# A change to a kernel

A Trainium2 kernel in Tile for eight cores. Each change is traced through the code before it is run; then its result is given, and at the end why.

## The inputs

From the reference program:

~~~python
kernel_name = 'mk_early_fusion_d1_tok_img1024_r4_28f49a'
~~~

The reference program's inputs, by name, type and shape, before any split over the cores:

~~~text
x: bfloat16 [8, 1024, 256, 4]
txt: bfloat16 [8, 32, 256]
L0_tok_conv_w: bfloat16 [1024, 4]
L0_tok_conv_b: bfloat16 [1024]
L0_tok_read: bfloat16 [4]
L0_attn_Wq: bfloat16 [256, 256]
L0_attn_bq: bfloat16 [256]
L0_attn_Wk: bfloat16 [256, 256]
L0_attn_bk: bfloat16 [256]
L0_attn_Wv: bfloat16 [256, 256]
L0_attn_bv: bfloat16 [256]
L0_attn_Wo: bfloat16 [256, 256]
L0_attn_bo: bfloat16 [256]
L0_attn_m: bfloat16 [16]
L0_ffn_Wg: bfloat16 [8, 256]
L0_ffn_W1: bfloat16 [8, 256, 1024]
L0_ffn_b1: bfloat16 [8, 1024]
L0_ffn_W2: bfloat16 [8, 1024, 256]
L0_ffn_b2: bfloat16 [8, 256]
~~~

## The kernel

This version passes the check below.

~~~python
import numpy as np
import ml_dtypes
import concourse.bass as bass
import concourse.tile as tile
from concourse import mybir
from concourse.libnrt import (
    TRN2_NUM_CORES_PER_NODE,
    PhysicalAddress,
    get_dma_mask_from_physical,
    logical_to_physical_core_id,
)
from concourse.kernels.custom_comms.operand import DstId, remote_transfer
BF = mybir.dt.bfloat16
F32 = mybir.dt.float32
F16 = mybir.dt.float16
U16 = mybir.dt.uint16
U32 = mybir.dt.uint32
I32 = mybir.dt.int32
A = mybir.AluOpType
AF = mybir.ActivationFunctionType
AX = mybir.AxisListType
ET = mybir.EngineType
CAP = 320
CAPS = 336
YN = 1104 + CAPS
CAPG = 2218.0
NE = 8
GROUPS = [list(range(0, 4)), list(range(4, 9))]
NODE = TRN2_NUM_CORES_PER_NODE
def input_shard_spec():
    b = ("core_a", "core_b", "hbm")
    return {"x": (b, None, None, None), "txt": (b, None, None)}
def rank0_sends(node_id_4):
    phys = [logical_to_physical_core_id(lg, node_id_4, trn_type="TRN2") for lg in range(NODE)]
    progs = {}
    for lg, ps in enumerate(phys):
        dst = phys[lg - lg % 8]
        progs[ps] = (lg % 8, dst, get_dma_mask_from_physical(ps, dst))
    return tuple(progs[p] for p in range(NODE))
def kernel(tc, ins, outs):
    nc = tc.nc
    V, S_, G, T = nc.vector, nc.scalar, nc.gpsimd, nc.tensor
    out = outs[0]
    ins = {k: v[tuple(slice(None) for _ in v.shape)] for k, v in ins.items()}
    p = np.arange(128)
    cbh = {}
    parts = []
    def add(name, a):
        cbh[name] = (sum(q.shape[1] for q in parts), a.shape[1])
        parts.append(np.asarray(a, np.float32))
    add("ident", np.eye(128))
    add("mask32", (p[:, None] // 4 == np.arange(32)[None]))
    add("m4", (p[:, None] % 4 == np.arange(4)[None]))
    na0 = sum(q.shape[1] for q in parts)
    add("blk16", (p[:, None] // 16 == p[None] // 16))
    add("tri", (p[:, None] < p[None]))
    add("ones", np.ones((128, 128)))
    add("ecaps", np.tile(CAPS * np.arange(8.0), (128, 1)))
    cb_np = np.concatenate(parts, 1).astype(ml_dtypes.bfloat16)
    cbl = dict(cbh)
    cbh.clear()
    parts.clear()
    add("iota16", np.tile(np.arange(16.0), (128, 1)))
    add("iota8", np.tile(np.arange(8.0), (128, 1)))
    add("rsel", (p[:, None] % 16 == p[None] % 16))
    add("m8", (p[:, None] // 16 == np.arange(8)[None]))
    add("tokid", (p[:, None] + 128.0 * np.arange(5)[None]) * ((p[:, None] < 32) | (np.arange(5)[None] < 4)))
    add("lt8", np.tile((np.arange(8)[None] < np.arange(8)[:, None]).reshape(1, 64), (128, 1)))
    add("ones1", np.ones((128, 128)))
    cf_np = np.concatenate(parts, 1).astype(np.float32)
    cfl = dict(cbh)
    ch_np = np.tile(16.0 * np.arange(NE * CAPS // 16), (128, 1)).astype(np.float16)
    ch_d = nc.inline_tensor(ch_np, name="ch")
    cb_d = nc.inline_tensor(cb_np, name="cb")
    cf_d = nc.inline_tensor(cf_np, name="cf")
    same = rank0_sends(0) == rank0_sends(1)
    inc_all = sum(bin(m).count("1") for r, d, m in rank0_sends(0)[:8] if r != 0)
    from contextlib import ExitStack
    with ExitStack() as st:
        cst = st.enter_context(tc.sbuf_pool(name="cst", bufs=1))
        wk = st.enter_context(tc.sbuf_pool(name="wk", bufs=2))
        pa = tc.sbuf_pool(name="pa", bufs=1)
        pa_ = pa.__enter__()
        xd = ins["x"].rearrange("b t d v -> (b t) (d v)").rearrange("(i p) c -> p i c", p=128)
        xall = pa_.tile([128, 8, 1024], BF, name="xall")
        zw = cst.tile([128, 512], BF, name="zw")
        V.memset(zw[:], 0.0)
        cb = cst.tile([128, cb_np.shape[1]], BF, name="cb")
        cvs = pa_.tile([8, 640], BF, name="cvs")
        iota16a = cst.tile([128, NE * CAPS // 16], F16, name="iota16a")
        rd = pa_.tile([128, 4], BF, name="rd")
        cf = cst.tile([128, cf_np.shape[1]], F32, name="cf")
        wqkv = pa_.tile([128, 2, 768], BF, name="wqkv")
        wo = cst.tile([128, 2, 256], BF, name="wo")
        brow = cst.tile([1, 1024], BF, name="brow")
        onesr = cst.tile([1, 512], BF, name="onesr")
        mrow = cst.tile([128, 16], BF, name="mrow")
        stg = pa_.tile([98, 128], BF, name="stg")
        txt = pa_.tile([32, 256], BF, name="txt")
        w1 = cst.tile([128, NE, 2, 1024], BF, name="w1")
        w2 = cst.tile([128, NE, 8, 256], BF, name="w2")
        S_.dma_start(cvs[:, 0:512], ins["L0_tok_conv_w"].rearrange("(k p) j -> k (p j)", k=8))
        S_.dma_start(cb[:, 0:na0], cb_d[:, 0:na0])
        G.dma_start(rd[:], ins["L0_tok_read"].partition_broadcast(128))
        for i in (0, 1):
            nc.sync.dma_start(xall[:, i, :], xd[:, i, :])
        S_.dma_start(cvs[:, 512:640], ins["L0_tok_conv_b"].rearrange("(k p) -> k p", k=8))
        G.dma_start(txt[:], ins["txt"].rearrange("b t d -> (b t) d"))
        G.dma_start(mrow[:], ins["L0_attn_m"].partition_broadcast(128))
        G.dma_start(cb[:, na0:], cb_d[:, na0:])
        G.dma_start(cf[:], cf_d[:])
        G.dma_start(iota16a[:], ch_d[:])
        nc.sync.dma_start(xall[:, 2:4, :], xd[:, 2:4, :])
        for j, n in enumerate(("L0_attn_Wk", "L0_attn_Wv", "L0_attn_Wq")):
            nc.sync.dma_start(wqkv[:, :, j * 256 : (j + 1) * 256], ins[n].rearrange("(c p) f -> p c f", p=128))
        for i in (4, 6):
            nc.sync.dma_start(xall[:, i : i + 2, :], xd[:, i : i + 2, :])
        for j, n in enumerate(("L0_attn_bk", "L0_attn_bv", "L0_attn_bo", "L0_attn_bq")):
            nc.sync.dma_start(brow[:, j * 256 : (j + 1) * 256], ins[n].unsqueeze(0))
        nc.sync.dma_start(wo[:], ins["L0_attn_Wo"].rearrange("(c p) f -> p c f", p=128))
        nc.sync.dma_start(stg[0:64, :], ins["L0_ffn_b1"].rearrange("e (m p) -> (e m) p", p=128))
        nc.sync.dma_start(stg[64:80, :], ins["L0_ffn_b2"].rearrange("e (m p) -> (e m) p", p=128))
        nc.sync.dma_start(stg[80:82, :], ins["L0_attn_bq"].rearrange("(m p) -> m p", p=128))
        nc.sync.dma_start(stg[82:98, :], ins["L0_ffn_Wg"].rearrange("e (m p) -> (e m) p", p=128))
        for e in range(NE):
            nc.sync.dma_start(w1[:, e], ins["L0_ffn_W1"][e].rearrange("(c p) h -> p c h", p=128))
            nc.sync.dma_start(w2[:, e], ins["L0_ffn_W2"][e].rearrange("(m p) d -> p m d", p=128))
        V.memset(onesr[:], 1.0)
        def cbs(n):
            o, w = cbl[n]
            return cb[:, o : o + w]
        def cfs(n):
            o, w = cfl[n]
            return cf[:, o : o + w]
        ident = cbs("ident")
        ones = cbs("ones")
        h = cst.tile([128, 9, 256], F32, name="h")
        h2 = h
        hnT = pa_.tile([128, 2, 1056], BF, name="hnT")
        qhT = cst.tile([128, 2, 1056], BF, name="qhT")
        recv = cst.tile([128, 7, 9, 256], BF, name="recv")
        xT = pa_.tile([128, 8, 1028], BF, name="xT")
        V.memset(xT[:, :, 0:4], 0.0)
        psA = tc.psum_pool(name="psA", bufs=1)
        pp = psA.__enter__()
        st.enter_context(tc.manual_schedule())
        kvb = pp.tile([128, 512], F32, name="kvb")
        kvacc = kvb[:, 0:256].rearrange("p (a b) -> p a b", a=2)
        def warm(n, N=512):
            for _ in range(n):
                T.matmul(kvb[:, 0:N], lhsT=zw[:, 0:128], rhs=zw[:, 0:N], start=True, stop=True)
        warm(10)
        cvp = pp.tile([128, 5, 8], BF, tag="misc", name="misc", bufs=1)
        for j in range(5):
            src = cvs[:, 0:512].rearrange("k (p j) -> k p j", j=4)[:, :, j] if j < 4 else cvs[:, 512:640]
            T.transpose(cvp[:, j, :], src, ident[0:8, 0:8])
        rp = cst.tile([128, 4], F32, name="rp")
        V.tensor_tensor(rp[:], rd[:], cbs("m4"), op=A.mult)
        readp = cst.tile([128, 1], F32, name="readp")
        V.tensor_reduce(readp[:], rp[:], axis=AX.X, op=A.add)
        cwr = pa_.tile([128, 8, 4], F32, name="cwr")
        V.tensor_scalar(cwr[:], cvp[:, 0:4, :].rearrange("p j k -> p k j"), readp[:], None, op0=A.mult)
        Sm = pa_.tile([128, 32, 32], BF, name="Sm")
        for q, eng in ((0, V), (1, G)):
            eng.tensor_tensor(
                Sm[:, q * 16 : q * 16 + 16, :],
                cbs("mask32").unsqueeze(1).to_broadcast([128, 16, 32]),
                cwr[:, q * 4 : q * 4 + 4, :].rearrange("p k j -> p (k j)").unsqueeze(2).to_broadcast([128, 16, 32]),
                op=A.mult,
            )
        warm(12)
        cbT = cst.tile([128, 8], BF, name="cbT")
        V.tensor_copy(cbT[:], cvp[:, 4, :])
        mrd = pa_.tile([128, 32], BF, name="mrd")
        V.tensor_scalar(mrd[:], cbs("mask32"), readp[:], None, op0=A.mult)
        hbp = pp.tile([128, 256], F32, tag="hp", name="hp", bufs=2)
        for k in range(8):
            T.matmul(hbp[:, k * 32 : k * 32 + 32], lhsT=cbT[:, k : k + 1].to_broadcast([128, 128]), rhs=mrd[:], start=True, stop=True)
        hb = pa_.tile([128, 256], F32, name="hb")
        V.tensor_copy(hb[:], hbp[:])
        cvals = cst.tile([128, 6], F32, name="cvals")
        for j, v in enumerate((float(np.e), 1056.0, -0.5, 1e-5, 1e-30)):
            V.memset(cvals[:, j : j + 1], v)
        ec, c1056, cmh, ceps, ctiny = (cvals[:, j : j + 1] for j in range(5))
        mm = cst.tile([128, 2, 8], F32, name="mm")
        V.tensor_tensor(mm[:], mrow[:].rearrange("p (a b) -> p a b", a=2), cfs("m8").unsqueeze(1).to_broadcast([128, 2, 8]), op=A.mult)
        sc = cst.tile([128, 2], F32, name="sc")
        V.tensor_reduce(sc[:], mm[:], axis=AX.X, op=A.add)
        V.tensor_scalar(sc[:], sc[:], -1.0, 80.0, op0=A.mult, op1=A.min)
        G.tensor_tensor(sc[:], ec.to_broadcast([128, 2]), sc[:], op=A.pow)
        V.tensor_scalar(sc[:], sc[:], 1.0, None, op0=A.add)
        V.reciprocal(sc[:], sc[:])
        V.tensor_scalar(sc[:], sc[:], -1.0, None, op0=A.mult)
        G.tensor_tensor(sc[:], c1056.to_broadcast([128, 2]), sc[:], op=A.pow)
        rep16 = cst.tile([16, 128], F16, name="rep16")
        V.tensor_copy(rep16[:], cfs("rsel")[0:16, :])
        def layernorm(src, dst, P, act, eng):
            bs = wk.tile([128, 6], F32, name="bs", bufs=4)
            V.bn_stats(bs[0:P, :], src)
            mv = wk.tile([128, 2], F32, name="mv", bufs=4)
            V.bn_aggr(mv[0:P, :], bs[0:P, :])
            rs = wk.tile([128, 1], F32, name="rs", bufs=4)
            if act:
                S_.activation(rs[0:P, :], mv[0:P, 1:2], AF.Abs_reciprocal_sqrt, bias=ceps[0:P])
            else:
                V.tensor_scalar(rs[0:P, :], mv[0:P, 1:2], 1e-5, None, op0=A.add)
                G.tensor_tensor(rs[0:P, :], rs[0:P, :], cmh[0:P], op=A.pow)
            if eng is S_:
                nm = wk.tile([128, 1], F32, name="nm", bufs=4)
                V.scalar_tensor_tensor(nm[0:P, :], mv[0:P, 0:1], -1.0, rs[0:P, :], op0=A.mult, op1=A.mult)
                S_.activation(dst, src, AF.Identity, bias=nm[0:P, :], scale=rs[0:P, :])
            else:
                eng.tensor_scalar(dst, src, mv[0:P, 0:1], rs[0:P, :], op0=A.subtract, op1=A.mult)
        G.memset(recv[:].rearrange("p a b c -> p (a b c)").bitcast(U32), 0)
        dact = cst.tile([128, 1], F32, name="dact")
        T.matmul(kvb[:, 0:256], lhsT=zw[0:1, 0:128], rhs=zw[0:1, 0:256], start=True, stop=False, skip_group_check=True)
        G.tensor_copy(h[0:32, 8, :], txt[:])
        def late_prep():
            stp = pp.tile([128, 98], BF, tag="misc", name="misc", bufs=1)
            T.transpose(stp[:], stg[:], ident[0:98, 0:98])
            bT = cst.tile([128, 82], F32, name="bT")
            V.tensor_copy(bT[:], stp[:, 0:82])
            wgT = cst.tile([128, 8, 2], BF, name="wgT")
            V.tensor_copy(wgT[:].rearrange("p e c -> p (e c)"), stp[:, 82:98])
            return bT, wgT
        def tile_a(i):
            P = 128 if i < 8 else 32
            t0 = i * 128
            if i < 8:
                tp = pp.tile([128, 8, 128], BF, tag="tp", name="tp", bufs=2)
                for k in range(8):
                    T.transpose(tp[:, k, :], xall[:, i, k * 128 : k * 128 + 128], ident)
                S_.activation(xT[:, 0:4, 3 + t0 : 131 + t0], tp[:, 0:4, :], AF.Copy)
                V.tensor_copy(xT[:, 4:8, 3 + t0 : 131 + t0], tp[:, 4:8, :])
                yield
                hp = pp.tile([128, 256], F32, tag="hp", name="hp", bufs=2)
                for k in range(8):
                    for j in range(4):
                        T.matmul(hp[:, k * 32 : k * 32 + 32], lhsT=xT[:, k, t0 + j : t0 + j + 128], rhs=Sm[:, k * 4 + j, :], start=j == 0, stop=j == 3)
                V.tensor_tensor(h[:, i, :], hp[:], hb[:], op=A.add)
            else:
                G.tensor_copy(h[0:32, 8, :], txt[:])
            hn = wk.tile([128, 256], BF, name="hn")
            layernorm(h[0:P, i, :], hn[0:P, :], P, True, G if i < 6 else V)
            yield
            tp = pp.tile([128, 2, 128], BF, tag="misc", name="misc", bufs=1)
            for c in range(2):
                T.transpose(tp[:, c, 0:P], hn[0:P, c * 128 : c * 128 + 128], ident[0:P, 0:P])
            S_.activation(hnT[:, :, t0 : t0 + P], tp[:, :, 0:P], AF.Copy)
            yield
            kv = pp.tile([128, 512], F32, tag="kv", name="kv", bufs=2)
            T.matmul(kv[0:P, :], lhsT=ones[0:1, 0:P], rhs=brow[:, 0:512], start=True, stop=False)
            for c in range(2):
                T.matmul(kv[0:P, :], lhsT=hnT[:, c, t0 : t0 + P], rhs=wqkv[:, c, 0:512], start=False, stop=c == 1)
            sq = pa_.tile([128, 256], BF, name="sq", bufs=2)
            S_.activation(sq[0:P, :], kv[0:P, 0:256], AF.Square)
            ssq = wk.tile([128, 16], F32, name="ssq")
            V.tensor_reduce(ssq[0:P, :], sq[0:P, :].rearrange("p (a b) -> p a b", b=16), axis=AX.X, op=A.add)
            inv = wk.tile([128, 16], F32, name="inv")
            V.tensor_scalar(ssq[0:P, :], ssq[0:P, :], 1e-24, None, op0=A.max)
            S_.activation(inv[0:P, :], ssq[0:P, :], AF.Abs_reciprocal_sqrt)
            vv = pa_.tile([128, 256], BF, name="vv", bufs=2)
            S_.activation(vv[0:P, :], kv[0:P, 256:512], AF.Copy)
            yield
            kh = pa_.tile([128, 256], BF, name="kh", bufs=2)
            V.tensor_tensor(
                kh[0:P, :].rearrange("p (a b) -> p a b", b=16),
                kv[0:P, 0:256].rearrange("p (a b) -> p a b", b=16),
                inv[0:P, :].unsqueeze(2).to_broadcast([P, 16, 16]),
                op=A.mult,
            )
            yield
            for c in range(2):
                T.matmul(kvacc[:, c, :], lhsT=vv[0:P, c * 128 : c * 128 + 128], rhs=kh[0:P, c * 128 : c * 128 + 128],
                         start=False, stop=i == 7 and c == 1, skip_group_check=True)
        def q_block(t0, N):
            for f in range(2):
                qp = pp.tile([128, 512], F32, tag="tp", name="qp", bufs=2)
                T.matmul(qp[:, 0:N], lhsT=brow[:, 768 + f * 128 : 896 + f * 128], rhs=onesr[:, 0:N], start=True, stop=False)
                for c in range(2):
                    T.matmul(qp[:, 0:N], lhsT=wqkv[:, c, 512 + f * 128 : 640 + f * 128], rhs=hnT[:, c, t0 : t0 + N], start=False, stop=c == 1)
                sq = pa_.tile([128, 512], BF, name="sqq", bufs=2)
                S_.activation(sq[:, 0:N], qp[:, 0:N], AF.Square)
                yield
                sp = pp.tile([128, 512], F32, tag="hp", name="sp", bufs=2)
                T.matmul(sp[:, 0:N], lhsT=cbs("blk16"), rhs=sq[:, 0:N], start=True, stop=True)
                iv = pa_.tile([128, 512], F32, name="iv", bufs=2)
                S_.activation(iv[:, 0:N], sp[:, 0:N], AF.Abs_reciprocal_sqrt, bias=ctiny)
                V.scalar_tensor_tensor(qhT[:, f, t0 : t0 + N], iv[:, 0:N], 1e12, qp[:, 0:N], op0=A.min, op1=A.mult)
                yield
        def prep_gen():
            yield
            yield
            yield
            prep["bT"], prep["wgT"] = late_prep()
        prep = {}
        chains = [(0, tile_a(8), 0)] if False else []
        starts = [(i, tile_a(i)) for i in range(8)]
        starts.append((2, tile_a(8)))
        starts.append((9, q_block(0, 512)))
        starts.append((11, q_block(512, 512)))
        starts.append((12, q_block(1024, 32)))
        starts.append((5, prep_gen()))
        starts.sort(key=lambda t: t[0])
        live, tick = [], 0
        while starts or live:
            while starts and starts[0][0] <= tick:
                live.append(starts.pop(0)[1])
            for gen in list(live):
                try:
                    next(gen)
                except StopIteration:
                    live.remove(gen)
            tick += 1
        bT, wgT = prep["bT"], prep["wgT"]
        b1T, b2T = bT[:, 0:64], bT[:, 64:80]
        kvm = pa_.tile([128, 2, 128], BF, name="kvm")
        for c in range(2):
            V.scalar_tensor_tensor(kvm[:, c, :], kvacc[:, c, :], sc[:, c : c + 1], cbs("blk16"), op0=A.mult, op1=A.mult)
        M = cst.tile([128, 2, 256], BF, name="M")
        for c in range(2):
            mp = pp.tile([128, 256], F32, tag="hp", name="hp", bufs=2)
            T.matmul(mp[:], lhsT=kvm[:, c, :], rhs=wo[:, c, :], start=True, stop=True)
            V.tensor_copy(M[:, c, :], mp[:])
        psA.__exit__(None, None, None)
        pa.__exit__(None, None, None)
        pd = st.enter_context(tc.sbuf_pool(name="pd", bufs=1, reuse_waits="tile"))
        ps = st.enter_context(tc.psum_pool(name="psB", bufs=1, reuse_waits="tile"))
        cnt_all = cst.tile([1, 8, 16], F32, name="cnt_all")
        cc = st.enter_context(tc.collective(replica_groups=[list(range(8))], shared_outs=[recv[:], cnt_all[:]], sems=3))
        ys = []
        yps = []
        for k in range(2):
            y = pd.tile([128, YN], U32, name=f"y{k}")
            G.memset(y[:], 0)
            ys.append(y)
            yp = ps.tile([128, 512], F32, name=f"yp{k}")
            T.matmul(yp[:], lhsT=zw[0:1, 0:128], rhs=zw[0:1, 0:512], start=True, stop=True)
            yps.append(yp)
        def misc(shape, dt):
            return ps.tile(shape, dt, tag="misc", name="misc", bufs=2)
        def group(g):
            tiles = GROUPS[g]
            nt = len(tiles)
            ntok = sum(128 if i < 8 else 32 for i in tiles)
            d = dict(g=g, tiles=tiles, nt=nt, ntok=ntok, nb=2 * nt)
            hn2T = pd.tile([128, 576], U32, tag="hn2T", name="hn2T", bufs=2)
            mk = lambda n, shape, dt: d.__setitem__(n, pd.tile(shape, dt, name=f"{n}{g}"))
            d["hn2T"] = hn2T
            mk("lg", [128, nt, 8], F32)
            mk("mx", [128, nt, 8], F32)
            mk("ix", [128, nt, 8], U32)
            mk("oh", [128, 2, nt + 1, 8], BF)
            mk("idx", [128, NE * CAPS // 16 + 2], U16)
            mk("cidx", [128, 2 * nt * 8 + 8], U16)
            G.memset(d["oh"][:, :, nt, :], 0.0)
            G.memset(d["idx"][:, NE * CAPS // 16 :], 0)
            G.memset(d["cidx"][:, 2 * nt * 8 :], 0)
            if 8 in tiles:
                G.memset(d["lg"][:, nt - 1, :], 0.0)
                G.memset(d["mx"][:, nt - 1, :], 0.0)
                G.memset(d["ix"][:, nt - 1, :], 1000)
            return d
        def tile_b(d, ti):
            i = d["tiles"][ti]
            hb16 = d["hn2T"][:].bitcast(BF).rearrange("p (t c) -> p t c", c=2)
            lg, mx, ix = d["lg"], d["mx"], d["ix"]
            P = 128 if i < 8 else 32
            t0 = i * 128
            ap = misc([128, 256], F32)
            T.matmul(ap[0:P, :], lhsT=ones[0:1, 0:P], rhs=brow[:, 512:768], start=True, stop=False)
            for c in range(2):
                T.matmul(ap[0:P, :], lhsT=qhT[:, c, t0 : t0 + P], rhs=M[:, c, :], start=False, stop=c == 1)
            V.tensor_tensor(h2[0:P, i, :], ap[0:P, :], h[0:P, i, :], op=A.add)
            hn = wk.tile([128, 256], BF, name="hn")
            layernorm(h2[0:P, i, :], hn[0:P, :], P, True, S_ if ti % 2 else V)
            yield
            tp = misc([128, 2, 128], BF)
            for c in range(2):
                T.transpose(tp[:, c, 0:P], hn[0:P, c * 128 : c * 128 + 128], ident[0:P, 0:P])
            S_.activation(hb16[:, ti * 128 : ti * 128 + P, :], tp[:, :, 0:P].rearrange("p c t -> p t c"), AF.Copy)
            yield
            lp = misc([128, 8], F32)
            for c in range(2):
                T.matmul(lp[0:P, :], lhsT=hb16[:, ti * 128 : ti * 128 + P, c], rhs=wgT[:, :, c], start=c == 0, stop=c == 1)
            V.tensor_copy(lg[0:P, ti, :], lp[0:P, :])
            V.max(mx[0:P, ti, :], lg[0:P, ti, :])
            V.max_index(ix[0:P, ti, :], mx[0:P, ti, :], lg[0:P, ti, :])
        def phase_c(d):
            g, nt, nb = d["g"], d["nt"], d["nb"]
            n2 = nb + 2
            lg, mx, oh = d["lg"], d["mx"], d["oh"]
            pt = lambda shape, dt, n: pd.tile(shape, dt, name=f"{n}{g}")
            bc4 = lambda ap, k: ap.unsqueeze(1).unsqueeze(1).to_broadcast([128, 2, nt, k])
            ei = pt([128, 2, nt], F32, "ei")
            V.tensor_copy(ei[:], d["ix"][:, :, 0:2].rearrange("p i c -> p c i"))
            V.tensor_tensor(oh[:, :, 0:nt, :], bc4(cfs("iota8"), 8), ei[:].unsqueeze(3).to_broadcast([128, 2, nt, 8]), op=A.is_equal)
            yield
            ohf = oh[:].rearrange("p c i e -> p (c i) e")
            pq = misc([128, n2, 8], F32)
            T.matmul(pq[:].rearrange("p b e -> p (b e)"), lhsT=cbs("tri"), rhs=ohf.rearrange("p b e -> p (b e)"), start=True, stop=False, skip_group_check=True)
            real = [b for b in range(n2) if b % (nt + 1) != nt]
            for b in real:
                T.matmul(pq[:, b + 1 :, :], lhsT=ones, rhs=ohf[:, b, :].unsqueeze(1).to_broadcast([128, n2 - 1 - b, 8]), start=False, stop=False, skip_group_check=True)
            for c in range(2):
                T.matmul(pq[:, c * (nt + 1) : c * (nt + 1) + nt, :], lhsT=ones[0:1, :], rhs=cbs("ecaps")[0:1, :].unsqueeze(1).to_broadcast([1, nt, 8]),
                         start=False, stop=c == 1, skip_group_check=True)
            ecap = pt([128, 2, nt], F32, "ecap")
            V.tensor_scalar(ecap[:], ei[:], float(CAPS), float(CAP), op0=A.mult, op1=A.add)
            yield
            sel = pt([128, n2, 8], F32, "sel")
            V.tensor_tensor(sel[:], pq[:], ohf, op=A.mult)
            psel = pt([128, 2, nt + 1], F32, "psel")
            V.tensor_reduce(psel[:].rearrange("p c i -> p (c i)"), sel[:], axis=AX.X, op=A.add)
            sraw = psel[:, :, 0:nt]
            sli = pt([128, 2, nt], I32, "sli")
            V.tensor_tensor(sli[:], sraw, ecap[:], op=A.min)
            lo = pt([128, 2, nt], I32, "lo")
            V.tensor_scalar(lo[:], sli[:], 15, None, op0=A.bitwise_and)
            hi = pt([128, 2, nt], F32, "hi")
            V.tensor_tensor(hi[:], sli[:], lo[:], op=A.subtract)
            ohb = pt([128, 2, nt, 16], F16, "ohb")
            V.tensor_tensor(ohb[:], bc4(cfs("iota16"), 16), lo[:].unsqueeze(3).to_broadcast([128, 2, nt, 16]), op=A.is_equal)
            V.tensor_tensor(ohb[:], ohb[:], cfs("tokid")[:, 0:nt].unsqueeze(1).unsqueeze(3).to_broadcast([128, 2, nt, 16]), op=A.mult)
            na = NE * CAPS // 16
            ohas = []
            for b in range(nb):
                oha = pd.tile([128, na], F16, tag="oha", name="oha", bufs=10)
                (G if b % 4 == 3 else V).tensor_scalar(oha[:], iota16a[:], hi[:, b // nt, b % nt : b % nt + 1], None, op0=A.is_equal)
                ohas.append(oha)
            pos = pt([128, n2, 8], F32, "pos")
            V.tensor_copy(pos[:], pq[:])
            ne = pt([128, 8], I32, "ne")
            V.tensor_scalar(ne[:], pos[:, n2 - 1, :], 1.0, float(CAP), op0=A.max, op1=A.min)
            yield
            ip = misc([16, na], F32)
            for b in range(nb):
                T.matmul(ip[:], lhsT=ohb[:, b // nt, b % nt, :], rhs=ohas[b][:], start=b == 0, stop=b == nb - 1)
            i16 = pt([16, na], F16, "i16")
            S_.activation(i16[:], ip[:], AF.Copy)
            yield
            ip2 = misc([128, na], F32)
            T.matmul(ip2[:], lhsT=rep16[:], rhs=i16[:], start=True, stop=True)
            idx = d["idx"]
            V.tensor_scalar(idx[:, 0:na], ip2[:], float(d["ntok"] - 1), None, op0=A.min)
            xs = pd.tile([128, NE * CAPS], U32, tag="xs", name="xs", bufs=2)
            for k in range(4):
                a0 = k * 2 * CAPS // 16
                G.indirect_copy(xs[:, k * 2 * CAPS : (k + 1) * 2 * CAPS], d["hn2T"][:, 0 : d["ntok"]], idx[:, a0 : a0 + 2 * CAPS // 16 + 1], True)
            d.update(xs=xs, pos=pos, ne=ne)
            yield
            olt = pt([128, 2, nt, 8], BF, "olt")
            V.tensor_tensor(olt[:], ei[:].unsqueeze(3).to_broadcast([128, 2, nt, 8]), bc4(cfs("iota8"), 8), op=A.is_lt)
            yield
            of = misc([128, 8], F32)
            for b in range(nb):
                T.matmul(of[:], lhsT=ones, rhs=olt[:, b // nt, b % nt, :], start=b == 0, stop=b == nb - 1)
            off = pt([128, 8], I32, "off")
            V.tensor_copy(off[:], of[:])
            d["off"] = off
            offd = pt([128, 8], F32, "offd")
            V.tensor_tensor(offd[:], of[:], cbs("ecaps"), op=A.subtract)
            yield
            e2 = pt([128, nt, 9], F32, "e2")
            V.tensor_tensor(e2[:, :, 0:8], lg[:], mx[:, :, 0:1].to_broadcast([128, nt, 8]), op=A.subtract)
            V.tensor_tensor(e2[:, :, 8], mx[:, :, 1], mx[:, :, 0], op=A.subtract)
            th = pt([128, nt, 9], F32, "th")
            S_.activation(th[:], e2[:], AF.Tanh, scale=0.5)
            dn = pt([128, nt, 9], F32, "dn")
            V.tensor_scalar(dn[:], th[:], -1.0, 1.0, op0=A.mult, op1=A.add)
            V.reciprocal(dn[:], dn[:])
            V.scalar_tensor_tensor(th[:], th[:], 1.0, dn[:], op0=A.add, op1=A.mult)
            z = pt([128, nt], F32, "z")
            V.tensor_reduce(z[:], th[:, :, 0:8], axis=AX.X, op=A.add)
            gt = pt([128, 2, nt], F32, "gt")
            V.reciprocal(gt[:, 0, :], z[:])
            V.tensor_tensor(gt[:, 1, :], gt[:, 0, :], th[:, :, 8], op=A.mult)
            yield
            p2 = pt([128, 2, nt], F32, "p2")
            V.scalar_tensor_tensor(p2[:], ei[:], -float(CAPS), sraw, op0=A.mult, op1=A.add)
            ov = pt([128, 2, nt], F32, "ov")
            V.tensor_scalar(ov[:], p2[:], float(CAP), 1e6, op0=A.is_ge, op1=A.mult)
            osel = pt([128, 2, nt, 8], F32, "osel")
            V.tensor_tensor(osel[:], oh[:, :, 0:nt, :], bc4(offd[:], 8), op=A.mult)
            cs = pt([128, 2, nt], F32, "cs")
            V.tensor_reduce(cs[:], osel[:], axis=AX.X, op=A.add)
            V.tensor_tensor(cs[:], cs[:], sraw, op=A.add)
            yield
            rsx = pt([128, nb, 8], F32, "rsx")
            V.tensor_tensor(rsx[:], cfs("m8").unsqueeze(1).to_broadcast([128, nb, 8]),
                            cs[:].rearrange("p c i -> p (c i)").unsqueeze(2).to_broadcast([128, nb, 8]), op=A.mult)
            yield
            cp = misc([128, nb * 8], F32)
            T.matmul(cp[:], lhsT=cfs("rsel"), rhs=rsx[:].rearrange("p b a -> p (b a)"), start=True, stop=True)
            V.tensor_scalar(d["cidx"][:, 0 : nb * 8], cp[:], 1103.0, None, op0=A.min)
            d.update(p2=p2, gt=gt, ov=ov)
        def drops(ds):
            tots = []
            for d in ds:
                nt = d["nt"]
                tots.append((d["pos"][:, nt, :], d["pos"][:, 2 * nt + 1, :]))
            (a0, a), (b0, b) = tots
            cnt = cst.tile([128, 2, 8], F32, name="cnt")
            g1 = cst.tile([128, 8], F32, name="g1c1")
            V.tensor_tensor(g1[:], a, a0, op=A.subtract)
            g2 = cst.tile([128, 8], F32, name="g2c1")
            V.tensor_tensor(g2[:], b, b0, op=A.subtract)
            V.tensor_tensor(cnt[:, 0, :], a0, b0, op=A.add)
            V.tensor_tensor(cnt[:, 1, :], g1[:], g2[:], op=A.add)
            inc = cc.remote_dma_broadcast_einops(cnt_all[:], cnt[0:1].rearrange("p c e -> p (c e)"), remote_sem=cc.sems[0], repeat="R p f -> S p R f")
            cc.wait_inc(cc.sems[0], inc, acquire=[cnt_all[:]])
            for _ in range(14):
                yield
            cps = misc([128, 128], F32)
            T.matmul(cps[:], lhsT=cfs("ones1")[0:1, :], rhs=cnt_all[:].rearrange("p r f -> p (r f)"), start=True, stop=True)
            ca = cst.tile([128, 8, 2, 8], F32, name="ca")
            V.tensor_copy(ca[:].rearrange("p r c e -> p (r c e)"), cps[:])
            yield
            pid = V.partition_id()
            ltm = cst.tile([128, 8], F32, name="ltm")
            V.tensor_copy(ltm[:], cfs("lt8")[:, bass.ds(pid * 8, 8)])
            cm = cst.tile([128, 8, 2, 8], F32, name="cm")
            V.tensor_tensor(cm[:].rearrange("p r c e -> p r (c e)"), ca[:].rearrange("p r c e -> p r (c e)"), ltm[:].unsqueeze(2).to_broadcast([128, 8, 16]), op=A.mult)
            base = cst.tile([128, 2, 8], F32, name="base")
            V.tensor_reduce(base[:].rearrange("p c e -> p (c e)"), cm[:].rearrange("p r c e -> p (c e) r"), axis=AX.X, op=A.add)
            t0 = cst.tile([128, 8], F32, name="tall0")
            V.tensor_reduce(t0[:], ca[:, :, 0, :].rearrange("p r e -> p e r"), axis=AX.X, op=A.add)
            V.tensor_tensor(base[:, 1, :], base[:, 1, :], t0[:], op=A.add)
            yield
            for k, d in enumerate(ds):
                nt = d["nt"]
                adj = cst.tile([128, 2, 8], F32, name=f"adj{k}")
                V.tensor_tensor(adj[:, 1, :], base[:, 1, :], (a0, b0)[k], op=A.subtract)
                if k == 0:
                    V.tensor_copy(adj[:, 0, :], base[:, 0, :])
                else:
                    V.tensor_tensor(adj[:, 0, :], base[:, 0, :], a0, op=A.add)
                    V.tensor_tensor(adj[:, 1, :], adj[:, 1, :], g1[:], op=A.add)
                sl = cst.tile([128, 2, nt, 8], F32, name=f"sl{k}")
                V.tensor_tensor(sl[:], d["oh"][:, :, 0:nt, :], adj[:].unsqueeze(2).to_broadcast([128, 2, nt, 8]), op=A.mult)
                rk = cst.tile([128, 2, nt], F32, name=f"rk{k}")
                V.tensor_reduce(rk[:], sl[:], axis=AX.X, op=A.add)
                V.tensor_tensor(rk[:], rk[:], d["p2"][:], op=A.add)
                V.tensor_tensor(rk[:], rk[:], d["ov"][:], op=A.add)
                V.scalar_tensor_tensor(d["gt"][:], rk[:], CAPG, d["gt"][:], op0=A.is_lt, op1=A.mult)
                yield
        def ffn(d):
            g = d["g"]
            xs = d["xs"][:].bitcast(BF).rearrange("p (s c) -> p s c", c=2)
            yb = ys[g][:].bitcast(BF).rearrange("p (s c) -> p s c", c=2)
            def load_width(e):
                sl = d["ne"][0:1, e : e + 1]
                j = e % 4
                rp_ = T.value_load(sl, min_val=1, max_val=CAP)
                P1, P2 = T.shape_register(2 * j), T.shape_register(2 * j + 1)
                T.move_shape([P1, P2], [[(1, rp_)], [(2, rp_)]])
                ra = S_.value_load(sl, min_val=1, max_val=CAP)
                A1 = S_.shape_register(j)
                S_.move_shape([A1], [[(1, ra)]])
                return P1, P2, A1
            def f2(pv, dc):
                e, hT, (P1, P2, A1) = pv
                yp = yps[dc]
                for m in range(8):
                    T.matmul(yp[:, 0:CAP].shape_from_register(P1), lhsT=w2[:, e, m, dc * 128 : dc * 128 + 128], rhs=hT[:, m, :].shape_from_register(P1), start=m == 0, stop=m == 7)
                if dc == 0:
                    d["ro"] = V.value_load(d["off"][0:1, e : e + 1], min_val=0, max_val=1088)
                V.tensor_scalar(yb[:, bass.ds(d["ro"], CAP), dc], yp[:, 0:CAP], b2T[:, 2 * e + dc : 2 * e + dc + 1], None, op0=A.add)
            prev = None
            for e in range(NE):
                R = load_width(e)
                P1, P2, A1 = R
                hT = pd.tile([128, 8, CAP], BF, tag="hT", name="hT", bufs=2)
                for m in range(8):
                    acc = ps.tile([128, 512], F32, tag="acc", name="acc", bufs=4)
                    for c in range(2):
                        T.matmul(acc[:, 0:CAP].shape_from_register(P1), lhsT=w1[:, e, c, m * 128 : m * 128 + 128], rhs=xs[:, e * CAPS : e * CAPS + CAP, c].shape_from_register(P2), start=c == 0, stop=c == 1)
                    S_.activation(hT[:, m, :].shape_from_register(A1), acc[:, 0:CAP].shape_from_register(A1), AF.Gelu, bias=b1T[:, e * 8 + m : e * 8 + m + 1])
                    if prev is not None and m % 4 == 3:
                        f2(prev, m // 4)
                    yield
                prev = (e, hT, R)
            f2(prev, 0)
            f2(prev, 1)
        def combine(d):
            g, nt, nb = d["g"], d["nt"], d["nb"]
            tiles = d["tiles"]
            yg = pd.tile([128, 1280], U32, name=f"yg{g}")
            L = 528 if nt == 4 else 576
            ny = 1040 if nt == 4 else 1104
            for s in (0, nt * 128):
                G.indirect_copy(yg[:, s : s + L], ys[g][:, 0:ny], d["cidx"][:, s // 16 : s // 16 + L // 16 + 1], True)
            ygb = yg[:].bitcast(BF).rearrange("p (s c) -> p s c", c=2)
            fin = pd.tile([128, nt, 256], BF, name=f"fin{g}")
            if 8 in tiles:
                G.memset(fin[32:64, nt - 1, :], 0.0)
                G.memset(fin[64:128, nt - 1, :], 0.0)
            for _ in range(16 if g == 0 else 0):
                yield
            for ti, i in enumerate(tiles):
                P = 128 if i < 8 else 32
                tp = misc([128, 2, 2, 128], BF)
                for k in range(2):
                    b = k * nt + ti
                    for c in range(2):
                        T.transpose(tp[0:P, k, c, :], ygb[:, b * 128 : b * 128 + P, c], ident)
                tmp = wk.tile([128, 256], F32, name="tmp")
                V.scalar_tensor_tensor(tmp[0:P, :], tp[0:P, 0].rearrange("p c d -> p (c d)"), d["gt"][0:P, 0, ti : ti + 1], h2[0:P, i, :], op0=A.mult, op1=A.add)
                V.scalar_tensor_tensor(fin[0:P, ti, :], tp[0:P, 1].rearrange("p c d -> p (c d)"), d["gt"][0:P, 1, ti : ti + 1], tmp[0:P, :], op0=A.mult, op1=A.add)
                yield
                yield
            t0, t1 = tiles[0], tiles[-1] + 1
            sem = cc.sems[1 + g]
            for arm in tc.SwitchCoreId([ET.Pool], n=NODE if same else 4 * NODE):
                rank, dst, mask = rank0_sends(arm.node_id_4 & 1)[arm.pa.phys]
                if rank == 0:
                    cc.wait_inc(sem, inc_all, acquire=[recv[:, :, t0:t1, :]])
                else:
                    pa2 = PhysicalAddress.from_phys(dst)
                    cc.remote_dma_fused([
                        remote_transfer(dst_ids=[DstId(rid=pa2.rid, pnc=pa2.pnc)], dma_engine_mask=mask, remote_sem=sem.sem,
                                        src=fin[:], dst=recv[:, rank - 1, t0:t1, :])
                    ])
            q = [nc.sync] if g == 0 else [nc.sync, nc.scalar]
            full = [i for i in tiles if i < 8]
            nf = len(full)
            for r in range(8):
                o = out[r, full[0] * 128 : full[0] * 128 + nf * 128, :].rearrange("(i p) d -> p i d", p=128)
                q[r % len(q)].dma_start(o, fin[:, 0:nf, :] if r == 0 else recv[:, r - 1, t0 : t0 + nf, :])
            if 8 in tiles:
                q[0].dma_start(out[0, 1024:1056, :], fin[0:32, nt - 1, :])
                q[-1].dma_start(out[1:8, 1024:1056, :].rearrange("r p d -> p r d"), recv[0:32, :, 8, :])
        def step(gen):
            try:
                next(gen)
                return True
            except StopIteration:
                return False
        ds = [group(0), group(1)]
        jobs = [tile_b(d, ti) for d in ds for ti in range(d["nt"])]
        live, started = [], 0
        c0 = phase_c(ds[0])
        done0, n0 = 0, ds[0]["nt"]
        while started < len(jobs) or live:
            if started < len(jobs):
                live.append((started, jobs[started]))
                started += 1
            if done0 >= n0:
                step(c0)
            for t in list(live):
                if not step(t[1]):
                    live.remove(t)
                    done0 += t[0] < n0
        while step(c0):
            pass
        f = ffn(ds[0])
        side = [phase_c(ds[1]), drops(ds)]
        k = 0
        while step(f):
            k += 1
            if k % 3 == 0 and side and not step(side[0]):
                side.pop(0)
        f = ffn(ds[1])
        side.append(combine(ds[0]))
        k = 0
        while step(f):
            k += 1
            if k % 2 == 0 and side and not step(side[0]):
                side.pop(0)
        while side:
            if not step(side[0]):
                side.pop(0)
        for _ in combine(ds[1]):
            pass
~~~

## The check

Each version is built for the chip and then run in the instruction-level simulator with its race detector on. The run must end, and the outputs must be finite and agree with the reference within bounds. A version can fail by a data race, a semaphore race, a deadlock, NaN or inf, wrong values, a read of memory that it has not written, or a refusal by the build. The simulator fills memory that was never written with NaN and refuses most reads of bytes that still belong to an earlier tile. Tile gives a tile its slot at its first write; tiles of one tag take their slots in the order in which the code first writes them, while other ready work may be reordered; a deadlock over slots is found when the kernel is built.

## Change 1, to the kernel above

~~~diff
--- before.py
+++ after.py
@@ -85,6 +85,9 @@
         xall = pa_.tile([128, 8, 1024], BF, name="xall")
         zw = cst.tile([128, 512], BF, name="zw")
         V.memset(zw[:], 0.0)
+        dact = cst.tile([128, 1], F32, name="dact")
+        V.memset(dact[:], 1.0)
+        S_.activation(dact[:], dact[:], AF.Abs_reciprocal_sqrt)
         cb = cst.tile([128, cb_np.shape[1]], BF, name="cb")
         cvs = pa_.tile([8, 640], BF, name="cvs")
         iota16a = cst.tile([128, NE * CAPS // 16], F16, name="iota16a")
@@ -211,8 +214,6 @@
                 S_.activation(dst, src, AF.Identity, bias=nm[0:P, :], scale=rs[0:P, :])
             else:
                 eng.tensor_scalar(dst, src, mv[0:P, 0:1], rs[0:P, :], op0=A.subtract, op1=A.mult)
-        G.memset(recv[:].rearrange("p a b c -> p (a b c)").bitcast(U32), 0)
-        dact = cst.tile([128, 1], F32, name="dact")
         T.matmul(kvb[:, 0:256], lhsT=zw[0:1, 0:128], rhs=zw[0:1, 0:256], start=True, stop=False, skip_group_check=True)
         G.tensor_copy(h[0:32, 8, :], txt[:])
         def late_prep():
@@ -230,8 +231,10 @@
                 tp = pp.tile([128, 8, 128], BF, tag="tp", name="tp", bufs=2)
                 for k in range(8):
                     T.transpose(tp[:, k, :], xall[:, i, k * 128 : k * 128 + 128], ident)
-                S_.activation(xT[:, 0:4, 3 + t0 : 131 + t0], tp[:, 0:4, :], AF.Copy)
-                V.tensor_copy(xT[:, 4:8, 3 + t0 : 131 + t0], tp[:, 4:8, :])
+                if i % 2:
+                    V.tensor_copy(xT[:, :, 3 + t0 : 131 + t0], tp[:])
+                else:
+                    S_.activation(xT[:, :, 3 + t0 : 131 + t0], tp[:], AF.Copy)
                 yield
                 hp = pp.tile([128, 256], F32, tag="hp", name="hp", bufs=2)
                 for k in range(8):
@@ -306,7 +309,7 @@
         while starts or live:
             while starts and starts[0][0] <= tick:
                 live.append(starts.pop(0)[1])
-            for gen in list(live):
+            for gen in list(live)[::-1]:
                 try:
                     next(gen)
                 except StopIteration:
@@ -314,6 +317,7 @@
             tick += 1
         bT, wgT = prep["bT"], prep["wgT"]
         b1T, b2T = bT[:, 0:64], bT[:, 64:80]
+        G.memset(recv[:].rearrange("p a b c -> p (a b c)").bitcast(U32), 0)
         kvm = pa_.tile([128, 2, 128], BF, name="kvm")
         for c in range(2):
             V.scalar_tensor_tensor(kvm[:, c, :], kvacc[:, c, :], sc[:, c : c + 1], cbs("blk16"), op0=A.mult, op1=A.mult)
@@ -645,12 +649,12 @@
             if started < len(jobs):
                 live.append((started, jobs[started]))
                 started += 1
-            if done0 >= n0:
-                step(c0)
-            for t in list(live):
+            for t in list(live)[::-1]:
                 if not step(t[1]):
                     live.remove(t)
                     done0 += t[0] < n0
+            if done0 >= n0:
+                step(c0)
         while step(c0):
             pass
         f = ffn(ds[0])
~~~

### Trace

1. Hunks in order.
- `dact` moves up beside `zw`, gains a VectorE memset to 1.0 and an in-place ScalarE `Abs_reciprocal_sqrt`.
- The `G.memset(recv...)` and the old `dact` line leave the prologue.
- `tile_a` no longer splits the `xT` copy over ScalarE and VectorE; odd tiles use VectorE, even tiles ScalarE, over all 8 blocks (tag "tp", 2 slots).
- The front loop walks `list(live)[::-1]`, newest generator first (PSUM tags tp, hp, misc, kv).
- The `recv` memset reappears after that loop.
- The `tile_b` loop is reversed, and `step(c0)` follows it (tag misc, 2 slots).

2. `dact`: [128,1] F32, memset before the activation, element-aligned, both in SBUF. Nothing else uses it. Closed.

3. `xT` copies: `tp` is [128,8,128] BF, 2048 bytes, one PSUM bank. The Trainium skill's PSUM page lets VectorE and ScalarE read PSUM at any dtype. The destination `xT[:, :, 3+t0:131+t0]` joins the same two halves, so every byte read by `lhsT=xT[:, k, t0+j : ...]` is still written. Tile i also reads 3 columns from tile i-1, whose copy came one tick earlier. Legal.

4. `recv` memset: it sits before `pa.__exit__` and before `tc.collective(... shared_outs=[recv[:], cnt_all[:]])`. Its first readers and remote writers are in `combine`, later. Is anything else reading `recv` earlier? No printed line does. Closed.

5. Front loop, ticks by hand. Tile i<8: tick i transposes; i+1 hp and layernorm; i+2 misc; i+3 `kv` tile and its first write; i+4 `kh`, the last read of `kv`; i+5 kvacc. `tile_a(8)` starts at tick 2 and skips the first yield: tick 3 misc, tick 4 `kv`, tick 5 `kh`. The sort is stable, so live at tick 4 is [0,1,2,8,3,4].

6. Does "kv", `bufs=2`, still suffice at tick 4? In the old order tile 0 ran `kh` first, freeing kv(0); then kv(1) and kv(8) took two slots. In the new order the walk is 4,3,8,2,1,0. kv(0) is live from tick 3. Tile 8 writes kv(8): both slots held. Tile 1 then writes kv(1): it needs kv(0)'s slot. The last read of kv(0) is `V.tensor_tensor(kh..., kv[0:P, 0:256]...)` of tile 0, written after all of tile 1's stage.

7. Can that `kh` run ahead? Tile 1's stage puts `V.tensor_reduce(ssq...)` on VectorE before it. That needs `S_.activation(sq..., kv..., AF.Square)`, which needs the kv(1) matmul, which needs the slot of kv(0). The Trainium skill states that the VectorE queue is strict FIFO, so with code order kept, kh(0) stands behind an instruction that waits for it. This is a cycle.

8. Is code order kept? `st.enter_context(tc.manual_schedule())` is entered before the first PSUM tile, and the hand-made interleaving by ticks makes sense only if the written order is issued. Its definition is not printed. If ready work were reordered, kh(0), whose inputs exist since tick 3, could be pulled ahead and the cycle would vanish.

9. Later ticks, tag "tp" again through `qp`, `bufs=2`. q_block(0): qp at 9, read at 10, second qp at 11, read at 12. q_block(512): qp at 11, read at 12. q_block(1024): qp at 12. Old order at tick 12: two reads, then a new tile. New order: q_block(1024) writes its qp first, while two are live. The readers need `sp` matmuls that stand behind it on TensorE, whose matmuls the Trainium skill says start in program order. This is a second cycle of the same kind.

10. Tag hp (stage-local) and misc (written and read in one stage) survive the reversal: each tile's reads follow in the same step. kvacc's `stop=i == 7` still comes last, at tick 12, tile 8 having finished at 6.

11. `tile_b` loop: `misc` tiles are read within their step. pq, held by c0 over one yield, sees the same set of tile_b steps between its write and its reads as before. `done0` reaching 4 in a tick now lets c0 start in that same tick, after its inputs are written. Holds.

12. Weighing: steps 6 and 9 give two slot cycles, certain wherever written order is issued order; step 6 comes first. Nothing else found corrupts data. The forecast is a deadlock over the kv slots found at the build; the doubt is only whether the scheduler may hoist kh(0).

Verdict before the run: it deadlocks (chance of passing: 14 in 100).

### Result

The version deadlocked.

~~~text
concourse.bass_interp.DeadlockException: Deadlock detected!
Tile kv_519 (needed by I-520, InstMatmult from kernel.py::255) is waiting for a slot of tag 'kv' (without tag= or offset=, a tile's tag is its name) of pool 'psA' (bufs=2); all of that tag's slots are held by kv_437, kv_502.
If the tiles on a line above must be live at the same time, raise bufs= for their tag or give some of them another tag.
Core 0, ins I-521, InstMatmult from kernel.py::257 deadlocked waiting for instruction I-520, InstMatmult from kernel.py::255 to start in instruction I-521
Core 0, ins I-522, InstMatmult from kernel.py::257 deadlocked waiting for instruction I-521, InstMatmult from kernel.py::257 to start in instruction I-522
Core 0, ins I-524, InstActivation from kernel.py::259 deadlocked waiting for instruction I-522, InstMatmult from kernel.py::257 to complete in instruction I-524
Core 0, ins I-526, InstTensorReduce from kernel.py::261 deadlocked waiting for instruction I-524, InstActivation from kernel.py::259 to complete in instruction I-526
Core 0, ins I-528, InstTensorScalarPtr from kernel.py::263 deadlocked waiting for instruction I-526, InstTensorReduce from kernel.py::261 to complete in instruction I-528
Core 0, ins I-529, InstActivation from kernel.py::264 deadlocked waiting for instruction I-528, InstTensorScalarPtr from kernel.py::263 to complete in instruction I-529
Core 0, ins I-529, InstActivation from kernel.py::264 deadlocked waiting for instruction I-524, InstActivation from kernel.py::259 to start in instruction I-529
Core 0, ins I-531, InstActivation from kernel.py::266 deadlocked waiting for instruction I-522, InstMatmult from kernel.py::257 to complete in instruction I-531
Core 0, ins I-531, InstActivation from kernel.py::266 deadlocked waiting for instruction I-529, InstActivation from kernel.py::264 to start in instruction I-531
Core 0, ins I-531, InstActivation from kernel.py::266 deadlocked waiting for instruction I
~~~

## Trying a fix

Steps 6 and 7 found it: kv_519, needed by I-520, is tile 1's; kv_437 is tile 0's, kv_502 likely tile 8's; I-526 is the blocking reduce. Step 9's qp cycle needs mending too. The eight PSUM banks are full, so lifetimes, not bufs, must change; the reversed walk stays.

~~~diff
--- before.py
+++ after.py
@@ -265,5 +265,4 @@
             vv = pa_.tile([128, 256], BF, name="vv", bufs=2)
             S_.activation(vv[0:P, :], kv[0:P, 256:512], AF.Copy)
-            yield
             kh = pa_.tile([128, 256], BF, name="kh", bufs=2)
             V.tensor_tensor(
@@ -303,5 +302,5 @@
         starts.append((9, q_block(0, 512)))
         starts.append((11, q_block(512, 512)))
-        starts.append((12, q_block(1024, 32)))
+        starts.append((13, q_block(1024, 32)))
         starts.append((5, prep_gen()))
         starts.sort(key=lambda t: t[0])
~~~

Each kv tile is now last read by kh within its own stage, so no walk order can strand it. Starting the last q_block at 13 leaves at most two qp and two sqq live. At tick 4 vv(1) and kh(1) wait for kvacc of tile 0, which follows on TensorE with its inputs ready; hn(1) waits likewise at tick 2. Neither closes a cycle. The tile_b loop keeps two hn live. A later hidden fault is the remaining risk. Chance of passing: 85 in 100.

The patched version passed the check.

The run confirms that the two hunks together leave no slot cycle; it was on the simulator, not on a chip. The patch cures the fault. It does not test either hunk alone, so the qp cycle of step 9 stays recounted, not shown. Given up are the one-tick gap between kv and `kh`, and the last `q_block` starts a tick later. Walking the front loop forward again would also serve, but would undo part of the change.

## Why change 1 failed

The deciding rule is that a waiting first write must not stand, in written order, ahead of the read that frees its slot when that write, or an instruction that waits for it, stands ahead of the read, or of something the read needs, on an engine that keeps order. Here that engine is VectorE, under the `tc.manual_schedule()` of step 8. Before the change the forward walk wrote the oldest generator's read first, so each kv and qp slot was free, or freed by earlier instructions, when the next tile needed it.

On a chip. The build stops while the instructions are being ordered, so no program exists and nothing reaches a chip.

The trace in hindsight. Steps 5 to 7 decided it and hold. Step 8 left open whether `tc.manual_schedule()` keeps the written order, since its definition is not printed; the result settles that doubt for this case, since `kh` was not hoisted.

Step 9's second cycle recounts correctly, but no run shows it by itself: the failing build reports the kv slots. The patched version removes its condition, since at tick 12 both older blocks now read their qp and the third block first writes at tick 13.

To carry over. When the walk over interleaved generators is reversed under a manual schedule, recount the live tiles of each tag in the new written order, especially at a tick where a generator with fewer stages reaches the same stage as another, and check whether the freeing read, or an instruction that it needs, sits behind the waiting writer or its consumers on an engine that keeps order. A wait for a read written later is harmless where it does not, as with vv(1) in the patched version.
